# A change to a kernel

A Trainium2 kernel in raw Bass. Each change is traced through the code before it is run; then its result is given, and at the end why.

## The inputs

The reference program's inputs, by name, type and shape:

~~~text
L0_attn_x: float32 [4, 512, 128]
L0_attn_w_qkv: float32 [384, 128]
L0_attn_b_qkv: float32 [384]
L0_attn_w_out: float32 [128, 128]
L0_attn_b_out: float32 [128]
L0_ffn_Wg: float32 [128, 8]
L0_ffn_W1: float32 [8, 128, 256]
L0_ffn_b1: float32 [8, 256]
L0_ffn_W2: float32 [8, 256, 128]
L0_ffn_b2: float32 [8, 128]
L0_c: float32 [4, 128]
L0_wmod: float32 [128, 768]
L1_attn_Wq: float32 [128, 128]
L1_attn_Wk: float32 [128, 128]
L1_attn_Wv: float32 [128, 128]
L1_attn_Wo: float32 [128, 128]
L1_attn_bo: float32 [128]
L1_attn_betas: float32 [1, 4, 1, 1]
L1_attn_mem: float32 [4, 32, 32]
L1_attn_z: float32 [4, 32, 1]
L1_ffn_Wqkv: float32 [6, 128, 3072]
L1_ffn_q_scale: float32 [6, 64]
L1_ffn_k_scale: float32 [6, 64]
L1_ffn_Wo: float32 [6, 1024, 128]
L1_ffn_ln_g: float32 [6, 128]
L1_ffn_ln_b: float32 [6, 128]
L1_ffn_W1: float32 [6, 128, 682]
L1_ffn_b1: float32 [6, 682]
L1_ffn_W2: float32 [6, 341, 128]
L1_ffn_b2: float32 [6, 128]
L1_c: float32 [4, 128]
L1_wmod: float32 [128, 768]
~~~

## The kernel

This version passes the check below. Parts that the changes do not touch are left out, as marked.

~~~python
import math
from contextlib import ExitStack
import numpy as np
import concourse.bass as bass
from concourse import mybir
F32 = mybir.dt.float32
F32R = mybir.dt.float32r
BF16 = mybir.dt.bfloat16
ALU = mybir.AluOpType
ACT = mybir.ActivationFunctionType
AX = mybir.AxisListType
P = 128
B = 4
S = 512
T = S // P
# ... lines 16 to 20 left out
DEPTH, HL, DL, WIN = 6, 16, 64, 32
INNER = HL * DL
PAIRS = HL // 2
# ... lines 24 to 26 left out
GW = 32
G = P // GW
# ... lines 29 to 80 left out
def build(nc, ins, out):
    ctx = ExitStack()
    with ctx:
# ... lines 84 to 99 left out
        bst = sb("bst", [P, 2, 2, G])
# ... lines 101 to 115 left out
        QstB = nc.alloc_sbuf_tensor_at("QstB", [P, G, S], F32R, offset=wqkv_at)
        KstB = nc.alloc_sbuf_tensor_at("KstB", [P, G, S], F32R, offset=wqkv_at + 4 * G * S)
        wqkv = sb("wqkv", [P, 3, INNER])
        w_lo = nc.alloc_sbuf_tensor_at("w_lo", [P, 3, INNER], F32R, offset=wqkv_at)
        w_hi = (sb("wq_hi", [P, INNER], F32R), sb("wk_hi", [P, INNER], F32R),
                nc.alloc_sbuf_tensor_at("wv_hi", [P, INNER], F32R, offset=biases_at))
        assert here() >= wqkv_at + 8 * G * S
        wo_at = here()
        VhB = nc.alloc_sbuf_tensor_at("VhB", [P, T, H0, PADH], F32, offset=wo_at)
        wo = sb("wo", [P, PAIRS, P])
# ... lines 126 to 130 left out
        qks = sb("qks", [P, 2, DEPTH + 1, DL])
        lcol = sb("lcol", [P, DEPTH, 9])
# ... lines 133 to 150 left out
        slab = sb("slab", [P, (2 * G + 2) * S])
        Qst = nc.alloc_sbuf_tensor_at("Qst", [P, G, S], F32R, offset=slab_at)
        Kst = nc.alloc_sbuf_tensor_at("Kst", [P, G, S], F32R, offset=slab_at + 4 * G * S)
        Qm = nc.alloc_sbuf_tensor_at("Qm", [P, 2, S], F32R, offset=slab_at + 8 * G * S)
# ... lines 155 to 173 left out
        wst = a.take(2 * 2 * G, P).rearrange("p (k j g) r -> p k j g r", k=2, j=2)
# ... lines 175 to 220 left out
        ra = a.take(2, 2 * INNER).rearrange("p r (k n) -> p r k n", k=2)
        rb = a.take(2, INNER)
        sq = a.take(2, S)
        Vt = a.take(2, INNER)
# ... lines 225 to 231 left out
        spare = a.take(3, INNER)
        spare_lo = nc.alloc_sbuf_tensor_at("w_loB", [P, 3, INNER], F32R, offset=spare_at)
        spare_hi = tuple(nc.alloc_sbuf_tensor_at(f"w{n_}_hiB", [P, INNER], F32R,
                                                 offset=arena_at + 4 * (a.at + k_ * INNER))
                         for k_, n_ in enumerate("qkv"))
        a.take(3, INNER)
# ... lines 238 to 242 left out
        W_IN = (wqkv, spare)
        W_LO = (w_lo, spare_lo)
        W_HI = (w_hi, spare_hi)
# ... lines 246 to 249 left out
        V2 = slab[:, 0:G * INNER].rearrange("p (b w f) -> p b w f", b=2, w=G)
        On = slab[:, G * INNER:(G + 1) * INNER]
# ... lines 252 to 265 left out
        ld_q, ld_k, ld_v, ld_wo, ld_ff = sem("ld_q"), sem("ld_k"), sem("ld_v"), sem("ld_wo"), sem("ld_ff")
# ... lines 267 to 295 left out
        wh_ok, wl_ok = (sem("wq_h"), sem("wk_h"), sem("wv_h")), (sem("wq_l"), sem("wk_l"), sem("wv_l"))
        pj_mm, sq_ev, rot_ev, ss_ok, qk_rdy, v_cp = (
            sem("pj_mm"), sem("sq_ev"), sem("rot_ev"), sem("ss_ok"), sem("qk_rdy"), sem("v_cp"))
        qk_tr, qk_cp, sc_mm, t_sub, e_exp, ri_ok = (
            sem("qk_tr"), sem("qk_cp"), sem("sc_mm"), sem("t_sub"), sem("e_exp"), sem("ri_ok"))
# ... lines 301 to 333 left out
        def wait(eng, s_, v_):
            if v_ > 0:
                eng.wait_ge(s_, v_)
        block = ctx.enter_context(nc.Block())
        N_CONST = []
        NB = DEPTH * B
# ... lines 340 to 342 left out
        class Slot:
            def __init__(self, l, b, t):
# ... lines 345 to 347 left out
                first, last = l == 0, l == DEPTH
                self.later = 0 < l < DEPTH
# ... lines 350 to 360 left out
                self.ahead = None if last or (b == B - 1 and l == DEPTH - 1) else (b + 1) % B * S
# ... lines 362 to 364 left out
        def run_slots(slot):
            for l in range(DEPTH):
# ... lines 367 to 377 left out
        def _(sp):
            def load(dst, src, late=0):
                sp.dma_start(dst, src, allow_slow_non_contiguous=True).then_inc((ld_const, ld_mid, ld_late)[late], 16)
                N_CONST.append(late)
            x_v = ins["L0_attn_x"].rearrange("b (t p) k -> b p t k", p=P)
            def load_x(b):
                sp.dma_start(rows(b), x_v[b]).then_inc(ld_x[b], 16)
            load(ident[:, :], ins["ident"])
            load_x(0)
            for k in range(2):
                load(cT[:, k, :], ins[f"L{k}_c"].rearrange("b k -> k b"))
            for k in range(2):
                load(wmod[:, k, :], ins[f"L{k}_wmod"])
            load(wnat[:, 0:3, :], ins["L0_attn_w_qkv"].rearrange("(a n) k -> n a k", a=3))
            for k, n in enumerate(("L0_attn_w_out", "L1_attn_Wq", "L1_attn_Wk", "L1_attn_Wv", "L1_attn_Wo")):
                load(wnat[:, 3 + k, :], ins[n])
            load(beta[:, 0, :], ins["L1_attn_betas"].rearrange("a h b c -> (a h b c)").partition_broadcast(P))
            sp.wait_ge(zeroed, 1)
            for j in range(2):
                for c in range(3):
                    load(bst[c * GW:(c + 1) * GW, 0, j, :],
                         ins["L0_attn_b_qkv"][j * P:(j + 1) * P].rearrange("(g r) -> r g", g=G), 1)
            load(bv[:, :], ins["L0_attn_b_qkv"][2 * P:3 * P].partition_broadcast(P), 1)
            load(bout[:, 0:1], ins["L0_attn_b_out"].unsqueeze(1), 1)
            load(bout[:, 1:2], ins["L1_attn_bo"].unsqueeze(1), 1)
            load(hm[:, :], ins["hm"], 1)
            load(alibi, ins["alibi"], 1)
            for b in range(1, B):
                load_x(b)
            load(wg[:, :], ins["L0_ffn_Wg"], 2)
            load(mw1, ins["L0_ffn_W1"].rearrange("e k h -> k e h"), 2)
            load(mw2, ins["L0_ffn_W2"].rearrange("e (c k) n -> k e c n", c=2), 2)
            for c in range(2):
                load(mb1[:, :, c], ins["L0_ffn_b1"][:, c * P:(c + 1) * P].rearrange("e k -> k e"), 2)
            load(mb2[:, :], ins["L0_ffn_b2"], 2)
            load(rev[:, :, :], ins["rev"], 2)
            load(causal, ins["causal"], 2)
            sp.wait_ge(zeroed, 3)
            for h in range(H1):
                load(memz[h * D1:(h + 1) * D1, h * D1:(h + 1) * D1], ins["L1_attn_mem"][h], 2)
                load(memz[h * D1:(h + 1) * D1, P + h:P + h + 1], ins["L1_attn_z"][h], 2)
            load(wmask[:, :, :], ins["wmask"], 2)
            load(rot[:, :, :, :], ins["rot"], 2)
            load(qks[:, 0, 0:DEPTH, :], ins["L1_ffn_q_scale"].partition_broadcast(P), 2)
            load(qks[:, 1, 0:DEPTH, :], ins["L1_ffn_k_scale"].partition_broadcast(P), 2)
            for k, n in enumerate(("L1_ffn_ln_g", "L1_ffn_ln_b", "L1_ffn_b2")):
                load(lcol[:, :, k], ins[n].rearrange("l k -> k l"), 2)
            for k, (o, n) in enumerate(CH):
                for part_ in range(2):
                    load(lcol[0:n, :, 3 + 3 * part_ + k],
                         ins["L1_ffn_b1"][:, part_ * DI + o:part_ * DI + o + n].rearrange("l k -> k l"), 2)
            w_v = ins["L1_ffn_Wo"].rearrange("l (p k) n -> l k p n", k=P)
            def qkv_piece(l, k, i):
                r = slice(i * GW, (i + 1) * GW)
# ... lines 432 to 440 stand in the diff
                sp.dma_start(w1[:, :], ins["L1_ffn_W1"][l:l + 1].rearrange("a k n -> (a k) n")
                             ).then_inc(ld_w1, 16)
            def ff_weights(l):
                wait(sp, w2_mm, l * B)
                for k, (o, n) in enumerate(CH):
# ... lines 446 to 452 stand in the diff
                for u in range(2):
                    f = slice(u * S, (u + 1) * S)
                    for w in range(1, G):
                        sp.dma_start(V2[u * DL:(u + 1) * DL, t % 2, w, :],
                                     Vt[(w - 1) * WIN:(w + 1) * WIN, t % 2, f]).then_inc(v2_in[t % 2], 16)
                    sp.dma_start(V2[u * DL + WIN:(u + 1) * DL, t % 2, 0, :], Vt[0:WIN, t % 2, f]
                                 ).then_inc(v2_in[t % 2], 16)
                    if t > 0:
                        sp.dma_start(V2[u * DL:u * DL + WIN, t % 2, 0, :], Vt[P - WIN:P, 1 - t % 2, f]
# ... lines 462 to 478 stand in the diff
                sp.wait_ge(s_ev, b + 1)
                sp.dma_start(gate_mem[b], sT[0:NE, :]).then_inc(gate_out, 16)
                if b == 0:
                    sp.wait_ge(pv_done, B * H0 // 4)
                if b >= 2:
                    sp.wait_ge(m_sc, (b - 1) * NE)
                sp.wait_ge(gate_out, b * 16 + 16)
                for n in range(TURNED, NE):
                    sp.dma_start(gate_rows[:, b % 2, n - TURNED, :], gate_mem[b, n].partition_broadcast(P)
                                 ).then_inc(gate_in[n], 16)
            for b in range(B):
                gate_spread(b)
            sp.wait_ge(scores, B * H0 * T + 3 * H1 * T)
            for k in range(3):
# ... lines 493 to 499 stand in the diff
            run_slots(slot)
            windows(TZ, T - 1)
            out_v = out.rearrange("b (t p) k -> b p t k", p=P)
            for b in range(B):
                sp.wait_ge(f_cp, b + 1)
                sp.dma_start(out_v[b], fout[:, b, :].rearrange("p (t k) -> p t k", k=P)).then_inc(st_out, 16)
            sp.wait_ge(st_out, 16 * B)
        n_const, n_mid, n_late = (16 * N_CONST.count(k) for k in range(3))
        def places(k):
            return (H0, H1)[k], k * B * H0, k * B * H0 * T, k * B * H0 // 4
        def made(k, b):
            return (k * B + b) * 2 * G
        @block.tensor
        def _(pe):
            def mm(o, l, r, start=True, stop=True, **k):
                return nc.tensor.matmul(o, l, r, start=start, stop=stop, **k)
            def tp(o, i):
                return nc.tensor.transpose(o, i, ident[0:i.shape[0], 0:i.shape[0]])
            def norm_in(sems, bank, src):
                for t in range(T):
                    last = tp(bank[:, t * P:(t + 1) * P], src[:, t * P:(t + 1) * P])
                last.then_inc(sems[0], 1)
            def norm_back(sems, bank, k):
                pe.wait_ge(sems[3], k + 1)
                for t in range(T):
                    last = tp(bank[:, t * P:(t + 1) * P], xn[:, t, :])
                last.then_inc(sems[4], 1)
            def ln_in_(m, b):
                norm_in(LNA, NORM_BANKS[m, b][0], X(b))
            def ln_back_(m, b):
                norm_back(LNA, NORM_BANKS[m, b][1], NORM_AT[m, b])
            def normed(m, b):
                pe.wait_ge(ln_out, NORM_AT[m, b] + 1)
            def x_turn(b, bank):
                pe.wait_ge(ld_x[b], 16)
                for t in range(T):
                    last = tp(bank[:, t * P:(t + 1) * P], rows(b)[:, t, :])
                last.then_inc(x_tr, 1)
            pe.wait_ge(ld_const, n_const)
            for g in range(2):
                for k in range(4):
                    last = tp(tr[:, g, k * P:(k + 1) * P], wnat[:, 4 * g + k, :])
                last.then_inc(set_tr, 1)
            x_turn(0, sc[:, 1])
            pe.wait_ge(silu_d, 1)
            for k in range(2):
                for j in range(6):
# ... lines 547 to 557 left out
            def stack_banks(k, b, lo, hi):
                for i in range(lo, hi):
# ... lines 560 to 562 left out
            def stacked(k, b):
                pe.wait_ge(st_lo, made(k, b) + 2 * G)
# ... lines 565 to 600 left out
            def weigh(k, g, i, lo, hi):
                nh = places(k)[0]
                for j in range(lo, hi):
                    for r in range(4):
                        h, q = 4 * g + r, slice(32 * r, 32 * r + 32)
# ... lines 606 to 610 left out
            def heads(k, h0, h1, each):
                nh, hb, sbs, gb = places(k)
                for h in range(h0, h1 + 2):
# ... lines 614 to 619 left out
                    for i in range(T):
                        if h < h1:
# ... lines 622 to 626 left out
                            mm(SBANK[n % 3][:, 0:(i + 1) * P], q_[:, i * P:(i + 1) * P],
                               KS[s_][:, hl // (nh // G), 0:(i + 1) * P]).then_inc(scores, 1)
# ... lines 629 to 652 left out
            def first_layer(h):
# ... lines 654 to 656 left out
                if b < B - 1:
# ... lines 658 to 669 left out
                    for f, i in enumerate(FILL.get(r, ())):
                        if f == 0:
                            pe.wait_ge(st_lo, made(0, b + 1) + i)
                        else:
                            wait(pe, o_tok, h // 4 - 1)
# ... lines 675 to 864 left out
            def project(g, t, c):
                low_, high_ = W_LO[g // (T * B) % 2], W_HI[g // (T * B) % 2]
                if c < 2:
                    wait(pe, v_cp, g * 2 - 1 + c)
                else:
                    pe.wait_ge(rot_ev, g * 4 + c - 1)
                x_, w_ = slice(t * P, (t + 1) * P), slice(c % 2 * S, (c % 2 + 1) * S)
# ... lines 872 to 874 left out
                mm(pj[:, c % 2], xs_lo[:, x_], high_[k][:, w_], start=False).then_inc(pj_mm, 1)
            def turn_rows(rows, done, ready, first, second):
                pe.wait_ge(ready, first)
                for pr in range(PAIRS):
                    if pr == PAIRS // 2 and second > first:
                        pe.wait_ge(ready, second)
                    for u in range(2):
                        r = slice(u * DL, (u + 1) * DL)
                        last = nc.tensor.transpose(tr[:, u, pr * DL:(pr + 1) * DL], rows(r, pr), ident[r, r])
                        if pr == PAIRS - 1:
                            last.then_inc(done, 1)
            def turn(g, t, j):
                pe.wait_ge(qk_rdy, g * 2 + j // 2 + 1)
                for u in range(4):
                    pr = 4 * (j % 2) + u
                    last = tp(tr[:, j % 2, u * P:(u + 1) * P], ra[:, t % 2, j // 2, pr * P:(pr + 1) * P])
                last.then_inc(qk_tr, 1)
            def turn_both(g, t, k):
                turn_rows(lambda r, pr: ra[r, t % 2, k, pr * P:(pr + 1) * P], qk_tr, qk_rdy, g * 2 + k + 1,
                          g * 2 + k + 1)
            def turn_probs(g, j):
                for u in range(4):
                    pr = 4 * j + u
                    last = tp(tr[:, j, u * P:(u + 1) * P], Ex[:, 2 * pr:2 * pr + 2, :])
                last.then_inc(e_tr, 1)
            def turn_out(g):
                turn_rows(lambda r, pr: On[r, pr * P:(pr + 1) * P], on_tr, on_ok, g * 2 + 1, g * 2 + 2)
            def window_scores(g, t, i):
# ... lines 903 to 905 left out
                for pr in range(4 * i, 4 * i + 4):
                    for u in range(2):
                        d = slice(u * DL, (u + 1) * DL)
                        for w in range(G):
                            last = mm(sc[w * WIN:(w + 1) * WIN, u, pr * 2 * WIN:(pr + 1) * 2 * WIN],
                                      qT[d, pr, w * WIN:(w + 1) * WIN],
                                      kT[d, pr, t % 2 * P + w * WIN:t % 2 * P + (w + 2) * WIN],
                                      start=False, stop=True, skip_group_check=True)
                if i == 1:
                    last.then_inc(sc_mm, 1)
            def values(n, g, t, i):
                pe.wait_ge(pt_cp, g * 2 + 1 + i)
                pe.wait_ge(v2_in[t % 2], windowed(g))
                wait(pe, on_ok, g * 2)
                for pr in range(4 * i, 4 * i + 4):
                    for u in range(2):
                        d = slice(u * DL, (u + 1) * DL)
                        for w in range(G):
                            q = slice(w * WIN, (w + 1) * WIN)
                            last = mm(oo[q, u, pr * DL:(pr + 1) * DL], PT[d, pr, q],
                                      V2[d, t % 2, w, pr * DL:(pr + 1) * DL], skip_group_check=True)
# ... lines 927 to 937 left out
            def slot(s_):
# ... lines 939 to 953 left out
                    if d_:
                        pe.wait_ge(pt_cp, (g - 1) * 2)
                    else:
                        pe.wait_ge(qk_cp, (g - 1) * 4 + 2)
                    turn_both(g - 1, t - 1, 1)
                def probs():
                    pe.wait_ge(e_exp, g - 1)
                    for j in range(2):
                        if c_:
                            pe.wait_ge(qk_cp, (g - 1) * 4 + j + 1)
                        else:
                            pe.wait_ge(o_cp, (g - 3) * 2 + j + 1)
                        turn_probs(g - 2, j)
                def values_(i):
                    if i == 0 and s_.mw is not None:
                        pe.wait_ge(y_att, s_.mw * T + s_.iw + 1)
                    if i == 0 and t == 0 and m2 is not None:
                        pe.wait_ge(lnb_out, m2 + 1)
                    if i == 0 and 1 <= t < 3 and m2 is not None:
                        pe.wait_ge(up_cp, m2 * 4 + 2 * t)
                    if i == 0 and t == 3 and m2 is not None:
                        pe.wait_ge(ff_ev, gated(m2, 2))
                    values(n2, g - 2, t2, i)
                def out_():
                    if c_:
                        pe.wait_ge(qk_cp, g * 4)
                    else:
                        pe.wait_ge(pt_cp, (g - 1) * 2)
                    turn_out(g - 2)
                def wo_quarter(m, i):
                    pe.wait_ge(o_cp, (m * T + i + 1) * 2)
                    tok, held = slice(i * P, (i + 1) * P), slice(i % 2 * P, (i % 2 + 1) * P)
                    for p_ in range(PAIRS):
                        last = mm(oo[:, 1, tok], wo[:, p_, :], oT[:, p_, held], start=(p_ == 0),
                                  stop=(p_ == PAIRS - 1))
                    last.then_inc(wo_mm, 1)
                def ff_down(m):
                    pe.wait_ge(ff_ev, gated(m, 2))
                    pe.wait_ge(ff_early, m + 1)
                    if b == 2:
                        pe.wait_ge(ld_ff, s_.l2 * 48 + 48)
                    pe.wait_ge(t_sub, g - 1)
                    for k, (o, w) in enumerate(CH):
                        last = mm(sc[:, 0], w2[0:w, k, :], fa[0:w, k, :], start=(k == 0), stop=(k == FFC - 1))
                    last.then_inc(w2_mm, 1)
                if b == 0 and t == 0:
                    pe.wait_ge(wl_ok[0], l + 1)
# ... lines 1001 to 1007 stand in the diff
                        pe.wait_ge(gelu_ev, gated(m2, 2))
                    wait(pe, on_ok, g * 2 - 4)
                    wo_quarter(s_.mw, s_.iw)
                if t == 3 and m1 is not None:
                    pe.wait_ge(t_sub, g - 1)
                    pe.wait_ge(xs_part, m1 * T + T)
                    norm_in(LNB, LNB_BANKS[0], xsF)
                queries(1)
                if g > 0:
                    crossing(g, 1)
                if g == 1:
                    turn_both(0, 0, 0)
                if t == 3 and m2 is not None:
                    ff_down(m2)
                if d_:
                    probs()
                if b == 0 and t == 0:
                    pe.wait_ge(wl_ok[1], l + 1)
                project(g, t, 2)
                if g == 0:
                    crossing(g, 1)
                if g == 2:
                    pe.wait_ge(y_in, B + 1)
                if d_:
                    values_(0)
                project(g, t, 3)
                crossing(g, 2)
                if c_:
                    turn_k()
                if d_:
                    values_(1)
                if b == 0 and t == 0:
                    pe.wait_ge(wl_ok[2], l + 1)
                project(g, t, 4)
                if g == 1:
                    pe.wait_ge(zeroed, 10)
                if c_:
                    window_scores(g - 1, (t - 1) % T, 0)
                if d_:
                    out_()
                if t < 3 and m2 is not None:
                    if b == 2 and t == 0:
                        pe.wait_ge(w1_l, s_.l2 + 1)
                    if t == 0:
                        pe.wait_ge(hb_h, m2 + 1)
                    pe.wait_ge(on_ok, g * 2 - 2)
                    ff_up(m2, t, oo)
# ... lines 1055 to 1067 left out
            def last_out_project(lo, hi):
                tok = slice(lo * P, hi * P)
                for p_ in range(PAIRS):
                    held = oT[:, p_, P:2 * P] if lo == 1 else oT_last[:, p_, :]
                    last = mm(oo[:, 0 if lo == 1 else 1, tok], wo[:, p_, :], held, start=(p_ == 0),
                              stop=(p_ == PAIRS - 1))
# ... lines 1074 to 1126 left out
        def _(ve):
# ... lines 1128 to 1138 left out
            def ln_apply(sems, bank, k):
                ve.wait_ge(sems[2], k + 1)
                for t in range(T):
                    last = v.tensor_scalar(xn[:, t, :], bank[:, t * P:(t + 1) * P], mv[:, t, 0:1],
                                           rstd[:, t:t + 1], ALU.subtract, ALU.mult)
# ... lines 1144 to 1190 left out
            for j in (GA, GB, 6 + GA, 6 + GB):
                ins_ = v.tensor_scalar(gsgn[:, :, j], modT[:, :, j], 0.0, 2.0, ALU.is_ge, ALU.mult)
            ch.do(ins_)
            for j in (GA, GB, 6 + GA, 6 + GB):
                ins_ = v.tensor_scalar(gneg[:, :, j], modT[:, :, j], -1.0, 0.25, ALU.mult, ALU.max)
            ch.do(ins_)
            for j in (GA, GB, 6 + GA, 6 + GB):
                ins_ = v.tensor_tensor(modT[:, :, j], modT[:, :, j], gneg[:, :, j], ALU.max)
            ch.do(ins_)
            for j in (GA, GB, 6 + GA, 6 + GB):
                ins_ = v.scalar_tensor_tensor(out=modT[:, :, j], in0=gsgn[:, :, j], scalar=-1.0,
                                              in1=modT[:, :, j], op0=ALU.add, op1=ALU.mult)
            ch.do(ins_)
            ve.sem_inc(mod_ok, 1)
            def low(k, b, i, bank):
                g_, j = i // 2, i % 2
                q = slice((j + 1) * GW, (j + 2) * GW)
                dst = (QS, KS)[j][(b + k) % 2][q, g_, :]
                ve.wait_ge(st_hi, made(k, b) + i + 1)
                v.scalar_tensor_tensor(out=dst, in0=bank[q], scalar=bst[q, k, j, g_:g_ + 1],
                                       in1=dst, op0=ALU.add, op1=ALU.subtract).then_inc(st_lo, 1)
            def value_rows(k, b, bank):
# ... lines 1213 to 1216 left out
                if k == 0:
                    for t in range(T):
                        ins_ = v.tensor_tensor(dst[:, t, :, 0:d], src[:, t],
                                               bv[:, :].rearrange("p (h d) -> p h d", d=d), ALU.add)
                else:
                    ins_ = v.tensor_copy(dst[:, :, 0:H1, :], src)
                ins_.then_inc(v_ev, 1)
            def stack_banks(k, b, lo, hi):
                for i in range(lo, hi):
# ... lines 1226 to 1233 left out
            def memory(b, banks):
                ve.wait_ge(mem_mm, b + 1)
                for t in range(T):
                    z = (t % 2) * (P + H1) + P
                    ins_ = v.tensor_scalar(den[:, t, :], banks[t // 2][:, z:z + H1], 1e-6, None, ALU.add)
                ch.do(ins_)
# ... lines 1240 to 1242 left out
                for t in range(T):
                    z = (t % 2) * (P + H1)
                    ins_ = v.tensor_tensor(
# ... lines 1246 to 1248 left out
                ins_.then_inc(am_ok, 1)
            def mix(b):
# ... lines 1251 to 1253 left out
                for t in range(T):
                    ins_ = v.tensor_tensor(o[:, t], o[:, t],
                                           beta[:, 2, :].unsqueeze(2).broadcast_to([P, H1, D1]), ALU.mult)
                ch.do(ins_)
# ... lines 1258 to 1264 left out
            def group_out(k, g):
# ... lines 1266 to 1268 left out
                s_ = slice(4 * g % (2 * H0), 4 * g % (2 * H0) + 4)
# ... lines 1270 to 1316 left out
            def first_layer(h):
# ... lines 1318 to 1320 left out
                if b < B - 1:
# ... lines 1322 to 1324 left out
                    for f, i in enumerate(FILL.get(r, ())):
# ... lines 1326 to 1346 left out
            def route_in(b, bank):
# ... lines 1348 to 1350 left out
                v.tensor_tensor(R[0], lg, wide(0), ALU.subtract).then_inc(lg_sub, 1)
# ... lines 1352 to 1482 left out
            def table_rows(l, dst):
                for k in range(2):
                    qv = qks[:, k, l:l + 1, :]
                    v.tensor_tensor(dst[:, 2 * k], rot[:, 2 * k], qv.broadcast_to([P, T, DL]), ALU.mult)
                    for u in range(2):
                        h_ = slice(u * DL // 2, (u + 1) * DL // 2)
                        o_ = slice((1 - u) * DL // 2, (2 - u) * DL // 2)
# ... lines 1490 to 1500 left out
            def rotate(g, t, c):
                k, hf = c // 2, c % 2
                wait(ve, sum_ok, g * 2 + k - 1)
# ... lines 1504 to 1509 left out
                co = slice(hf * S, (hf + 1) * S)
# ... lines 1511 to 1520 left out
            def clamp(g, k):
                ve.wait_ge(ss_ok, g * 4 + 2 * k + 2)
                wait(ve, qk_rdy, g * 2 - 2 + k + 1)
                v.tensor_reduce(rr[:, k, :], ss[:, k, :, :], AX.X, ALU.max).then_inc(r_ok, 1)
            def soft1(g):
                ve.wait_ge(sc_mm, g + 1)
# ... lines 1527 to 1529 left out
                v.tensor_tensor(Tm.rearrange("p (a u) b -> p u a b", u=2),
                                sc[:, :, :].rearrange("p u (a b) -> p u a b", b=2 * WIN),
                                mx.rearrange("p (u a) -> p u a", u=2).unsqueeze(3)
                                .broadcast_to([P, 2, PAIRS, 2 * WIN]), ALU.subtract).then_inc(t_sub, 1)
# ... lines 1534 to 1539 left out
            def weighted(g):
                ve.wait_ge(ri_ok, g + 1)
                wait(ve, on_tr, g * 2)
                ve.wait_ge(o_mm, g + 1)
                for i in range(2):
                    a_ = slice(i * PAIRS // 2, (i + 1) * PAIRS // 2)
# ... lines 1546 to 1549 left out
            def weights_low(l, k):
                ve.wait_ge(wh_ok[k], l + 1)
                v.tensor_tensor(w_lo[:, k, :], wqkv[:, k, :], w_hi[k][:, :], ALU.subtract).then_inc(wl_ok[k], 1)
# ... lines 1553 to 1557 left out
            def slot(s_):
                l, b, t, n, g = s_.l, s_.b, s_.t, s_.n, s_.g
                new, c_, d_, m1, m2 = s_.new, s_.c_, s_.d_, s_.m1, s_.m2
                def shifted_attention():
                    part = YT[:, s_.yw:s_.yw + P]
                    lo, h_ = s_.iw * P, P // 2
                    n_ = min(P, S - 1 - lo)
# ... lines 1565 to 1567 left out
                    v.tensor_tensor(xsF[0:h_, lo:lo + P], oo[0:h_, 1, lo:lo + P], part[0:h_, :], ALU.add)
                    v.tensor_tensor(xsF[h_:P, lo + 1:lo + 1 + n_], oo[h_:P, 1, lo:lo + n_], part[h_:P, 0:n_],
# ... lines 1570 to 1576 left out
                wait(ve, qk_tr, (g - 2) * 4 + 2)
# ... lines 1578 to 1605 left out
                wait(ve, qk_tr, (g - 2) * 4 + 4)
                rotate(g, t, 2)
                if g == 0:
                    weights_low(l, 2)
# ... lines 1610 to 1625 left out
            def final_sum(b):
                if b == 0:
                    ve.wait_ge(sum_ok, NTILE * 2)
                ve.wait_ge(y_ff, (DEPTH - 1) * B + b + 2)
# ... lines 1630 to 1635 left out
            def last_attention(lo, hi):
                b = (B - 1) * S
                part = YT[:, b + lo * P:b + hi * P]
                ve.wait_ge(wo_mm, MZ * T + lo + 1)
                v.tensor_tensor(part, oo[:, 0 if lo == 1 else 1, lo * P:hi * P], part, ALU.add).then_inc(y_att, 1)
# ... lines 1641 to 1675 left out
        def _(ac):
# ... lines 1677 to 1698 left out
            def stack_banks(k, b, lo, hi):
                for i in range(lo, hi):
# ... lines 1701 to 1742 left out
            def first_layer(h):
# ... lines 1744 to 1746 left out
                if b < B - 1:
                    if r == 2:
                        norm_end("A", b + 1)
                    for f, i in enumerate(FILL.get(r, ())):
# ... lines 1751 to 1786 left out
            def second_layer():
# ... lines 1788 to 1802 left out
                def ending(h):
# ... lines 1804 to 1807 left out
                    if h == 16:
                        weights_high(0, 0)
# ... lines 1810 to 1813 left out
                        weights_high(0, 1)
                        weights_high(0, 2)
# ... lines 1816 to 1827 left out
            def shifted(dst, y, lo, hi):
                act(dst[0:hp, lo:hi], y[0:hp, lo:hi], ACT.Copy)
                a_ = max(lo, 1)
                return act(dst[hp:P, a_:hi], y[hp:P, a_ - 1:hi - 1], ACT.Copy)
            def weights_high(l, k):
                ac.wait_ge(LD_W[k], (l + 1) * G * 16)
                act(W_HI[l % 2][k][:, :], W_IN[l % 2][:, k, :], ACT.Copy).then_inc(wh_ok[k], 1)
# ... lines 1835 to 1842 left out
            def square(g, c):
                ac.wait_ge(pj_mm, g * 6 + c + 1)
                act(sq[:, c % 2], pj[:, c % 2], ACT.Square).then_inc(sq_ev, 1)
            def copy_v(g, t, c):
                ac.wait_ge(pj_mm, g * 6 + c + 5)
# ... lines 1848 to 1863 left out
            def mask(g, t):
                wait(ac, t_sub, g)
                act(sc[:, :, :].rearrange("p u (a b) -> p (u a) b", b=2 * WIN),
                    wmask[:, 1 if t == 0 else 0, :].unsqueeze(1).broadcast_to([P, HL, 2 * WIN]), ACT.Copy
                    ).then_inc(masked, 1)
            def take_probs(g, j):
                ac.wait_ge(e_tr, g * 2 + j + 1)
                if j == 0:
                    wait(ac, o_mm, g)
                act(PT[:, 4 * j:4 * j + 4, :], tr[:, j].rearrange("p (a b) -> p a b", b=P), ACT.Copy
                    ).then_inc(pt_cp, 1)
            def take_out(g, t, j, dst=oT):
                ac.wait_ge(on_tr, g * 2 + j + 1)
                act(dst[:, :, t % 2 * P + j * DL:t % 2 * P + (j + 1) * DL], tr[:, j].rearrange("p (a b) -> p a b", b=DL),
                    ACT.Copy).then_inc(o_cp, 1)
            def up_high(l):
                ac.wait_ge(ld_w1, l * 16 + 16)
                act(w1_hi[:, :], w1[:, :], ACT.Copy).then_inc(w1_h, 1)
            def hidden_high(m):
                ac.wait_ge(lnb_out, m + 1)
                act(hB_hi[:, :], hB, ACT.Copy).then_inc(hb_h, 1)
            def take_up(m, k, bank):
                ac.wait_ge(w1_mm, m * FFC + k + 1)
                act(ge[:, k, :], bank[:, 1], ACT.Identity, bias=LC(m, 6 + k)).then_inc(up_cp, 1)
                act(fa[:, k, :], bank[:, 0], ACT.Identity, bias=LC(m, 3 + k)).then_inc(up_cp, 1)
            def gelu_early(m):
                ac.wait_ge(up_cp, m * 4 + 4)
                act(ge[:, 0:2, :], ge[:, 0:2, :], ACT.Gelu).then_inc(ge_early, 1)
            def gelu(m, k, bank):
                w = CH[k][1]
                ac.wait_ge(w1_mm, m * FFC + k + 1)
                act(ge[0:w, k, :], bank[0:w, 1], ACT.Gelu, bias=LC(m, 6 + k, w)).then_inc(gelu_ev, 1)
            def slot(s_):
                l, b, t, n, g = s_.l, s_.b, s_.t, s_.n, s_.g
                new, c_, d_, m1, m2 = s_.new, s_.c_, s_.d_, s_.m1, s_.m2
                g2, t2 = g - 2, (t - 2) % T
                wait(ac, ss_ok, g * 4 - 1)
                square(g, 0)
                if g > 0:
                    copy_v(g - 1, (t - 1) % T, 1)
                if d_:
                    ac.wait_ge(t_sub, g - 1)
                    wait(ac, e_tr, g2 * 2)
                    wait(ac, sm_ok, g2)
                    act(Ex, Tm, ACT.Exp, scale=8.0).then_inc(e_exp, 1)
                if t == 3:
                    inverse_root(g - 1, 1)
                wait(ac, ss_ok, g * 4)
                square(g, 1)
                if g > 0:
                    crossing(g, 1)
# ... lines 1915 to 1922 stand in the diff
                ac.wait_ge(ss_ok, g * 4 + 1)
                square(g, 2)
                if g == 0:
                    crossing(g, 1)
                if c_ and t < 3:
                    mask(g - 1, (t - 1) % T)
                if t == 3:
                    inverse_root(g, 0)
                if c_ and t == 3:
                    if m2 is not None:
                        ac.wait_ge(y_ff, m2 + 2)
                    if m1 is not None:
                        ac.wait_ge(lnb_norm, m1 + 1)
                    mask(g - 1, (t - 1) % T)
                ac.wait_ge(ss_ok, g * 4 + 2)
                square(g, 3)
                if c_:
                    take_qk_part(g - 1, (t - 1) % T, 2)
                    take_qk_part(g - 1, (t - 1) % T, 3)
                if t < 3:
                    inverse_root(g, 0)
                if s_.ahead is not None and t == 1:
                    if l > 0 or b == B - 1:
                        ac.wait_ge(y_ff, n + 1 - B + 2)
                    ac.wait_ge(pj_mm, n * (6 * T) + 6)
                    shifted(xs_hi, YT[:, s_.ahead:s_.ahead + S], 0, P).then_inc(xs_h, 1)
                if t == 2 and m2 is not None:
                    function_tables(GELU_SET)
                    gelu_early(m2)
                if b == 1 and t == 3:
                    up_high(l)
                if t == 0:
                    wait(ac, pj_mm, n * (6 * T))
                    shifted(xs_hi, YT[:, s_.y0:s_.y0 + S], P, S).then_inc(xs_h, 1)
                if g >= 2:
                    ac.wait_ge(v2_in[(t - 1) % 2], windowed(g - 1))
                    ac.wait_ge(v2_in[t % 2], windowed(g - 2))
                copy_v(g, t, 0)
                if d_:
                    wait(ac, wo_mm, g2 - 1)
                    take_out(g2, t2, 0)
                    take_out(g2, t2, 1)
                if t < 2 and m2 is not None:
                    if t == 0:
                        wait(ac, ff_early, m2)
                        wait(ac, w2_mm, m2)
                    take_up(m2, t, oo)
# ... lines 1970 to 2012 left out
        def _(gp):
            p_ = nc.gpsimd
            ch = Chain(gp, pool_c)
            p_.memset(bst[:, :, :, :], 0.0).then_inc(zeroed, 1)
            p_.memset(memz[:, :], 0.0).then_inc(zeroed, 1)
            p_.memset(lcol[:, :, :], 0.0).then_inc(zeroed, 1)
            ch.do(p_.memset(half_neg[:, :], -0.5))
            def power(sems, k):
                gp.wait_ge(sems[7], k + 1)
                p_.tensor_scalar(rstd[:, :], mv[:, :, 1], 1.0, EPS, ALU.mult, ALU.add).then_inc(sems[1], 1)
                gp.wait_ge(sems[1], k + 1)
                p_.tensor_tensor(rstd[:, :], rstd[:, :], half_neg[:, 0:T], ALU.pow).then_inc(sems[2], 1)
            def mask_heads():
                for h in range(B * H0):
                    b, hl = divmod(h, H0)
                    if hl == 2 and b < B - 1:
                        power(LNA, NORM_AT["A", b + 1])
                    if hl == 10 and b >= 1:
                        power(LNA, NORM_AT["B", b - 1])
                    g_ = hl // (H0 // G)
                    gp.wait_ge(st_lo, made(0, b) + 2 * g_ + 1)
                    if h >= 2:
                        gp.wait_ge(scores, (h - 1) * T)
                    p_.tensor_scalar(Qm[:, h % 2, :], QS[b % 2][:, g_, :], hm[:, hl % (H0 // G):hl % (H0 // G) + 1],
                                     1.0, ALU.mult, ALU.mult).then_inc(q_masked, 1)
            power(LNA, 0)
            gp.wait_ge(ld_mid, n_mid)
            mask_heads()
            for area in (xs_hi[:, 0:1].bitcast(F32), xs_lo[:, 0:1].bitcast(F32), xsF[:, 0:1],
                         qks[:, :, DEPTH, :]):
                p_.memset(area, 0.0).then_inc(zeroed, 1)
            for i in range(NORM_AT["B", B - 1], len(NORMS) - 2):
                power(LNA, i)
            gp.wait_ge(scores, B * (H0 + H1) * T)
            p_.memset(V2, 0.0).then_inc(zeroed, 1)
            def add_parts(g, t, k):
                gp.wait_ge(rot_ev, g * 4 + 2 * k + 2)
                r_ = ra[:, t % 2, k, :]
                p_.tensor_tensor(r_, r_, rb[:, k, :], ALU.add).then_inc(sum_ok, 1)
            def newton(g, k):
                gp.wait_ge(pow_ok, g * 2 + k + 1)
                p_.tensor_tensor(rl[:, k, :], rs[:, k, :], rs[:, k, :], ALU.mult).then_inc(newt, 1)
                gp.wait_ge(newt, g * 8 + 4 * k + 1)
                p_.tensor_tensor(rl[:, k, :], rl[:, k, :], rr[:, k, :], ALU.mult).then_inc(newt, 1)
                gp.wait_ge(newt, g * 8 + 4 * k + 2)
                p_.tensor_scalar(rl[:, k, :], rl[:, k, :], -0.5, 1.5, ALU.mult, ALU.add).then_inc(newt, 1)
                gp.wait_ge(newt, g * 8 + 4 * k + 3)
                p_.tensor_tensor(rs[:, k, :], rs[:, k, :], rl[:, k, :], ALU.mult).then_inc(newt, 1)
            def scaled(g, t, k):
                gp.wait_ge(sum_ok, g * 2 + k + 1)
                gp.wait_ge(newt, g * 8 + 4 * k + 4)
                r3 = ra[:, t % 2, k, :].rearrange("p (h d) -> p h d", d=DL)
                p_.tensor_tensor(r3, r3, rs[:, k, :].unsqueeze(2).broadcast_to([P, HL, DL]), ALU.mult
                                 ).then_inc(qk_rdy, 1)
            def low_half(k, y, lo, hi):
                gp.wait_ge(xs_h, k)
                hp = P // 2
                p_.tensor_tensor(xs_lo[0:hp, lo:hi], y[0:hp, lo:hi], xs_hi[0:hp, lo:hi], ALU.subtract
                                 ).then_inc(xs_m, 1)
                gp.wait_ge(xs_m, k)
                a_ = max(lo, 1)
# ... lines 2074 to 2083 stand in the diff
            def gate_early(m):
                gp.wait_ge(ge_early, m + 1)
                p_.tensor_tensor(fa[:, 0:2, :], fa[:, 0:2, :], ge[:, 0:2, :], ALU.mult).then_inc(ff_early, 1)
            def hidden_low(m):
                gp.wait_ge(hb_h, m + 1)
                p_.tensor_tensor(hB_lo[:, :], hB, hB_hi[:, :], ALU.subtract).then_inc(hb_l, 1)
            def tables(l):
                wait(gp, rot_ev, (l - 1) * (T * B) * 4)
                dst = RT[l % 2]
                for k in range(2):
                    qv = qks[:, k, l:l + 1, :]
                    p_.tensor_tensor(dst[:, 2 * k], rot[:, 2 * k], qv.broadcast_to([P, T, DL]), ALU.mult)
                    for u in range(2):
                        h_ = slice(u * DL // 2, (u + 1) * DL // 2)
                        o_ = slice((1 - u) * DL // 2, (2 - u) * DL // 2)
                        last = p_.tensor_tensor(dst[:, 2 * k + 1, :, h_], rot[:, 2 * k + 1, :, h_],
                                                qks[:, k, l:l + 1, o_].broadcast_to([P, T, DL // 2]), ALU.mult)
                last.then_inc(tabs, 1)
            def slot(s_):
                l, b, t, n, g = s_.l, s_.b, s_.t, s_.n, s_.g
                if t == 3 and s_.m1 is not None:
                    power(LNB, s_.m1)
                if g > 0:
                    newton(g - 1, 1)
# ... lines 2108 to 2114 stand in the diff
                    low_half(n * 2 + 2, YT[:, s_.y0:s_.y0 + S], P, S)
                if s_.ahead is not None and t == 1:
# ... lines 2117 to 2126 stand in the diff
                if b == 1 and t == 3:
                    up_low(l)
                if g == 0:
                    power(LNA, NORM_AT["D", 2])
            weights_low(0, 0)
            weights_low(0, 1)
            gp.wait_ge(wl_ok[0], 1)
            low_half(1, YT[:, 0:S], 0, P)
            gp.wait_ge(pv_done, B // 2 * 10)
            p_.memset(kT[:, :, 0:WIN], 0.0).then_inc(zeroed, 1)
            p_.memset(ss[:, :, :, 1], 1e-24).then_inc(zeroed, 1)
            run_slots(slot)
            newton(TZ, 1)
            scaled(TZ, T - 1, 1)
            hidden_low(MY)
            power(LNB, MZ)
            hidden_low(MZ)
_INS = ['L0_attn_x', 'L0_attn_w_qkv', 'L0_attn_b_qkv', 'L0_attn_w_out', 'L0_attn_b_out', 'L0_ffn_Wg',
        'L0_ffn_W1', 'L0_ffn_b1', 'L0_ffn_W2', 'L0_ffn_b2', 'L0_c', 'L0_wmod', 'L1_attn_Wq', 'L1_attn_Wk',
        'L1_attn_Wv', 'L1_attn_Wo', 'L1_attn_bo', 'L1_attn_betas', 'L1_attn_mem', 'L1_attn_z',
        'L1_ffn_Wqkv', 'L1_ffn_q_scale', 'L1_ffn_k_scale', 'L1_ffn_Wo', 'L1_ffn_ln_g', 'L1_ffn_ln_b',
        'L1_ffn_W1', 'L1_ffn_b1', 'L1_ffn_W2', 'L1_ffn_b2', 'L1_c', 'L1_wmod']
def kernel(**inputs):
    import concourse.bacc as _bacc
    from concourse.bass_utils import run_bass_kernel_spmd as _run
    nc = _bacc.Bacc("TRN2", target_bir_lowering=False, num_devices=1)
    arrays, aps = {}, {}
    for name, a in [(n, inputs[n]) for n in _INS] + list(shape_constants().items()):
        a = np.ascontiguousarray(a)
        arrays[f"in_{name}"] = a
        aps[name] = nc.dram_tensor(f"in_{name}", a.shape, mybir.dt.from_np(a.dtype), kind="ExternalInput").ap()
    out = nc.dram_tensor("out_x", (B, S, P), F32, kind="ExternalOutput").ap()
    build(nc, aps, out)
    r = _run(nc, [arrays], core_ids=[0])
    return r.results[0]["out_x"]
~~~

## The check

Each version is built for the chip and then run in the instruction-level simulator with its race detector on. The run must end, and the outputs must be finite and agree with the reference within bounds. A version can fail by a data race, a semaphore race, a deadlock, NaN or inf, wrong values, a read of memory that it has not written, or a refusal by the build. The simulator fills memory that was never written with NaN and refuses most reads of bytes that still belong to an earlier tile.

## Change 1, to the kernel above

~~~diff
--- before.py
+++ after.py
@@ -432,9 +432,10 @@
                 sp.dma_start(W_IN[l % 2][r, k, :],
                              ins["L1_ffn_Wqkv"][l:l + 1, r, k * INNER:(k + 1) * INNER]
                              .rearrange("a k n -> (a k) n")).then_inc(LD_W[k], 16)
-            def wo_weights(l):
+            def wo_piece(l, i):
                 wait(sp, wo_mm, l * (T * B))
-                sp.dma_start(wo[:, :, :], w_v[l:l + 1].rearrange("a k p n -> (a k) p n")
+                pr = slice(2 * i, 2 * i + 2)
+                sp.dma_start(wo[:, pr, :], w_v[l:l + 1, :, pr, :].rearrange("a k p n -> (a k) p n")
                              ).then_inc(ld_wo, 16)
             def up_weights(l):
                 wait(sp, w1_mm, l * B * FFC)
@@ -446,7 +447,7 @@
                     sp.dma_start(w2[0:n, k, :],
                                  ins["L1_ffn_W2"][l:l + 1, o:o + n, :].rearrange("a k n -> (a k) n")
                                  ).then_inc(ld_ff, 16)
-            EARLY = 2
+            PIECES = {0: (0,), 1: (1, 2), 2: (3,), **{i: (i + 1,) for i in range(T - 1, 3 * G - 1)}}
             def windows(g, t):
                 sp.wait_ge(v_cp, g * 2 + 2)
                 wait(sp, o_mm, g - 1)
@@ -462,17 +463,19 @@
                                      ).then_inc(v2_in[t % 2], 16)
             def slot(s_):
                 l, b, t, g = s_.l, s_.b, s_.t, s_.g
-                i = g - l * (T * B) - EARLY
-                if l < DEPTH - 1 and 0 <= i < 3 * G:
-                    wait(sp, pj_mm, l * (T * B) * 6)
-                    sp.wait_ge(sc_mm, g - 1)
-                    qkv_piece(l + 1, i // G, i % G)
-                if s_.later and b == 0 and t == 2:
-                    wo_weights(l)
+                if l < DEPTH - 1:
+                    for i in PIECES.get(b * T + t, ()):
+                        wait(sp, pj_mm, l * (T * B) * 6)
+                        wait(sp, sc_mm, g - 1)
+                        qkv_piece(l + 1, i // G, i % G)
                 if s_.later and b == 1 and t == 3:
                     up_weights(l)
                 if s_.c_:
                     windows(g - 1, (t - 1) % T)
+                if s_.later and b == 0 and t == 2:
+                    for i in range(G):
+                        sp.wait_ge(pj_mm, g * 6 + 2 + i)
+                        wo_piece(l, i)
                 if s_.later and b == 1 and t == 3:
                     ff_weights(l)
             def gate_spread(b):
@@ -493,7 +496,8 @@
                 for i in range(G):
                     qkv_piece(0, k, i)
             sp.wait_ge(pv_done, B // 2 * 10)
-            wo_weights(0)
+            for i in range(G):
+                wo_piece(0, i)
             up_weights(0)
             ff_weights(0)
             sp.wait_ge(zeroed, 8)
@@ -1001,7 +1005,7 @@
                 queries(0)
                 if s_.mw is not None:
                     if b == 0 and t == 3:
-                        pe.wait_ge(ld_wo, l * 16 + 16)
+                        pe.wait_ge(ld_wo, (l + 1) * G * 16)
                     if 1 <= t < 3 and m2 is not None:
                         pe.wait_ge(up_cp, m2 * 4 + 2 * t - 1)
                     if t == 3 and m2 is not None:
@@ -1915,8 +1919,8 @@
                 if g == 1:
                     take_qk_part(0, 0, 0)
                     take_qk_part(0, 0, 1)
-                if t == 1 and b > 0 and l < DEPTH - 1:
-                    weights_high(l + 1, b - 1)
+                if t == 3 and b < 3 and l < DEPTH - 1:
+                    weights_high(l + 1, b)
                 if d_:
                     take_probs(g2, 0)
                     take_probs(g2, 1)
@@ -2074,10 +2078,15 @@
                 p_.tensor_tensor(xs_lo[hp:P, a_:hi], y[hp:P, a_ - 1:hi - 1], xs_hi[hp:P, a_:hi], ALU.subtract
                                  ).then_inc(xs_l, 1)
                 gp.wait_ge(xs_l, k)
-            def weights_low(l, k):
+            def weights_low(l, k, lo=0, hi=INNER):
                 gp.wait_ge(wh_ok[k], l + 1)
-                p_.tensor_tensor(W_LO[l % 2][:, k, :], W_IN[l % 2][:, k, :], W_HI[l % 2][k][:, :], ALU.subtract
-                                 ).then_inc(wl_ok[k], 1)
+                ins_ = p_.tensor_tensor(W_LO[l % 2][:, k, lo:hi], W_IN[l % 2][:, k, lo:hi], W_HI[l % 2][k][:, lo:hi],
+                                        ALU.subtract)
+                if hi == INNER:
+                    ins_.then_inc(wl_ok[k], 1)
+            def weights_quarter(l, b, i):
+                if b > 0 and l < DEPTH - 1:
+                    weights_low(l + 1, b - 1, i * INNER // 4, (i + 1) * INNER // 4)
             def up_low(l):
                 gp.wait_ge(w1_h, l + 1)
                 p_.tensor_tensor(w1_lo[:, :], w1[:, :], w1_hi[:, :], ALU.subtract).then_inc(w1_l, 1)
@@ -2108,7 +2117,13 @@
                     scaled(g - 1, (t - 1) % T, 1)
                 if t == 0 and s_.m2 is not None:
                     hidden_low(s_.m2)
+                if t == 2:
+                    weights_quarter(l, b, 1)
                 add_parts(g, t, 0)
+                if t == 1:
+                    weights_quarter(l, b, 0)
+                if t == 2:
+                    weights_quarter(l, b, 2)
                 newton(g, 0)
                 scaled(g, t, 0)
                 if t == 0:
@@ -2117,10 +2132,10 @@
                     low_half(n * 2 + 3, YT[:, s_.ahead:s_.ahead + S], 0, P)
                 if b == B - 1 and t == 1 and l < DEPTH - 1:
                     tables(l + 1)
-                if t == 1 and b > 0 and l < DEPTH - 1:
-                    weights_low(l + 1, b - 1)
                 if g == 1:
                     power(LNA, NORM_AT["D", 3])
+                if t == 3:
+                    weights_quarter(l, b, 3)
                 add_parts(g, t, 1)
                 if t == 2 and s_.m2 is not None:
                     gate_early(s_.m2)
~~~

### Trace

1. Hunks in order.
   - `wo_weights` becomes `wo_piece(l, i)`, which loads two of the eight pair slots of `wo` and adds 16 to `ld_wo`.
   - `EARLY` becomes `PIECES`, a map from slot in layer to qkv pieces.
   - SP `slot` issues the qkv pieces earlier, under `wait` instead of `sp.wait_ge`. The wo loads move behind `windows` and behind `pj_mm`.
   - The opening load of `wo` becomes four pieces.
   - PE waits for `(l + 1) * G * 16` on `ld_wo`.
   - ACT `weights_high(l + 1, b)` moves to `t == 3 and b < 3`.
   - Pool `weights_low` gets a column range, and `weights_quarter` spreads it over t = 1, 2, 2, 3.

2. Coverage of `wo`. With G = 4, i = 0..3 gives `pr` = 0:2, 2:4, 4:6, 6:8. PAIRS = HL // 2 = 8, so all is written. The source slice `w_v[l:l+1, :, pr, :]` has shape (1,128,2,128) and rearranges to (128,2,128), equal to the destination. Four pieces add 64 a layer: layer 0 ends at 64, layer 1 at 128, layer 5 at 384. PE asks 64, 128, 384. The Trainium skill's DMA page says only the full count means that all data landed; each PE target is the sum of every increment issued so far, so no early subset can meet it.

3. Does a new piece overwrite `wo` under a reader? For l = 1, `wait(sp, wo_mm, 16)` needs sixteen `wo_quarter` calls. PE's `ld_wo` wait sits at t = 3 of b = 0, the first quarter of the new layer, so the last old quarter falls in slot 18 (t = 2). The load is also issued in SP slot 18. The increment is on the last matmul of the quarter, so the reads are over. Closed by `wait(sp, wo_mm, l * (T * B))`.

4. Can the wo waits hang? At g = 18 SP waits `pj_mm` for 110, 111, 112, 113, which projects 1 to 4 of slot 18 supply. `project` there needs `v_cp` and `rot_ev`; `values` in slot 18 needs `v2_in` of tile 16, issued in SP slot 17. ACT's `copy_v(g, t, 0)` needs `windowed(g - 1)`, tile 17, and `windows(17, ...)` now stands before the wo waits in SP slot 18. That call waits `v_cp` 36, from ACT's `copy_v(g - 1, ..., 1)` at the start of its slot 18. No cycle is visible. PE then waits `ld_wo` 128 in slot 19, after the projects that release the pieces.

5. `PIECES` by hand: slot 0 has 0; slot 1 has 1, 2; slot 2 has 3; `range(3, 11)` gives slot 3 piece 4 up to slot 10 piece 11. Twelve pieces, each once. k = 0 is pieces 0..3 (done by slot 2), k = 1 is 4..7 (slots 3..6), k = 2 is 8..11 (slots 7..10). ACT reads at slots 3, 7 and 11, waiting `LD_W[k]` for (l + 2) * 64, which is layer 0's 64 plus 64 per layer through l + 1. It matches, and every awaited piece is issued in an earlier SP slot.

6. Does the earlier piece strike live data for l ≥ 1? `w_lo` sits at `wqkv_at` and `spare_lo` at `spare_at`, so loading `W_IN[(l+1)%2]` destroys the low weights of layer l - 1. SP first waits `pj_mm` ≥ l * 96. For l = 1, g = 16, that is 16 slots of six projects, and the increment is on the matmul reading `high_`, the last of its project; the skill's TensorE page says matmuls complete in program order. The old low weights are done with. `W_HI` is overwritten only after `LD_W`, which follows that same wait. At slot 0 the wait depends on PE ending slot 15, which needs windows issued by SP slot 15 or earlier; no cycle.

7. Layer 0 is different: `wait(sp, pj_mm, 0)` does nothing, and `wait(sp, sc_mm, g - 1)` is void for g = 0 and 1. Before, the first piece had `sc_mm` ≥ 1. Pieces 0, 1 and 2 now write `spare` with neither wait. Which older tensor might share that arena range? The arena layout and reset lines are left out. What still guards: SP has passed `pv_done` ≥ 20, `scores` ≥ B*H0*T + 3*H1*T and `zeroed` ≥ 8. The eighth memset is `V2`, issued after `scores` ≥ B*(H0+H1)*T. So all score matmuls are finished. The code's uses of `pv_done` (B*H0 // 4 for the first layer, 20 before reusing `VhB`) fit 20 being the end of both attentions, with the head counts unprinted.

8. What remains unfinished then is the tail: mix, output projection and the D norms, seen in `power(LNA, NORM_AT["D", 3])` at g = 1 and `y_in` at g = 2. Only a tail tensor placed over `spare` would race. The slots themselves already write `ra` and `sq`, also arena buffers, at g = 0 while that tail runs. This does not prove disjointness for `spare`, and the printed code names no tail buffer there. A residual risk stays.

9. Pool quarters. At b = 1, k = 0: t = 1 columns 0:256, t = 2 256:512 and 512:768, t = 3 768:1024; all INNER = 1024 covered. Each call waits `wh_ok[k]` ≥ l + 2, raised by ACT in slot 4k + 3, before slot 4k + 5. ACT's whole read of `W_IN` precedes the in-place subtraction, and source and target columns coincide. Only `hi == INNER` increments. Does that cover the first three? The skill says each Q7 core starts an instruction after finishing its share of the previous one and completion needs all eight, so the last quarter's completion covers the earlier quarters on the same partitions. The full-width calls keep their increment by the default `hi=INNER`.

10. PE's use: `wl_ok[2]` for layer l + 1 is raised at slot 15 of layer l, and PE waits l + 2 before project 4 of the next slot. Pool at slot 15 needs `wh_ok[2]` from slot 11 and nothing later than that. `wl_ok` counts stay one per layer and k. Operands are SBUF only, so Pool is legal.

11. Weighing: counts, coverage and order close on printed lines. The riskiest new access is the unguarded layer 0 write into `spare` at slots 0 and 1; the lines holding it are `sp.wait_ge(pv_done, B // 2 * 10)` and `sp.wait_ge(zeroed, 8)`. No printed line shows a live tenant there. The forecast is a pass, with a data race on that region as the alternative.

Verdict before the run: it passes the check (chance of passing: 69 in 100).

### Result

The version failed with a semaphore race.

~~~text
SemaphoreRace: SP (I-190) increments semaphore 107:ld_q from 64 to 80 and is not ordered after Activation (I-38677)'s wait for it >= 64, which can be met by SP (I-168) (incremented it to 16), SP (I-169) (incremented it to 32), SP (I-170) (incremented it to 48), SP (I-171) (incremented it to 64) and also by SP (I-169) (incremented it to 32), SP (I-170) (incremented it to 48), SP (I-171) (incremented it to 64) and this update: on hardware the wait may pass after either.
~~~

## Trying a fix

The message sets SP's update of `ld_q` from 64 to 80 against Activation's wait for 64. The 64 is layer 0's four pieces at 16 each, awaited by `weights_high(0, 0)`; the fifth increment is layer 1's piece 0. `PIECES` issues it in slot 0, where `wait(sp, pj_mm, l * (T * B) * 6)` and `wait(sp, sc_mm, g - 1)` both have no positive count, so neither waits. `pv_done` and `zeroed` do not order it after that wait or the four loads. Step 7 saw the void waits only as a memory risk. Before, the first piece waited for `sc_mm` 1. A repair must order piece 0 after Activation's wait. `pj_mm` 1 does: PE's first project follows `wl_ok[0]`, which follows `wh_ok[0]`. Pieces 1 to 3 inherit it; `ld_k` and `ld_v` pieces follow `sc_mm` waits.

~~~diff
--- before.py
+++ after.py
@@ -466,5 +466,5 @@
                 if l < DEPTH - 1:
                     for i in PIECES.get(b * T + t, ()):
-                        wait(sp, pj_mm, l * (T * B) * 6)
+                        sp.wait_ge(pj_mm, max(1, l * (T * B) * 6))
                         wait(sp, sc_mm, g - 1)
                         qkv_piece(l + 1, i // G, i % G)
~~~

In layer 0 each piece now follows the first project, hence Activation's wait on `ld_q`; later layers keep their count. That project needs nothing from SP's slots, since `windows` is not called in slot 0, so no cycle appears. The remaining risk is a tail tensor placed over `spare` or the second high weights in unprinted lines, which the first fault may have hidden. The new wait also orders more of the tail, so a pass is likelier. Chance of passing: 77 in 100.

The patched version passed the check.

The pass confirms that ordering layer 0's early pieces behind the first project removes the reported race and that no second fault shows; the patched version was not run on a chip. The patch cures the fault but adds more order than the reported race needs: piece 0 also waits for Pool's low half and the project. The try's claim that a repair must order piece 0 after Activation's wait was too strict, since order after the four counted increments is enough too. For that race, an SP wait before piece 0 for 1 on `wh_ok[0]`, or for 64 on `ld_q`, would also do. The printed lines do not show whether `spare` is free that early. Placing tenants over `spare` was a guess at left-out lines.

## Why change 1 failed

An increment outside a wait's count that can stand in for a counted one must be ordered after that wait or after the increments it counted; when DMAs in flight share a semaphore, a later one can fill an earlier one's count. Before, `EARLY = 2` held the piece behind `window_scores`, which PE reaches only after `wl_ok[0]`. On a chip ACT could convert rows of `wqkv` not yet landed; not run.

The trace in hindsight. Step 5 stopped too early. It found that ACT's targets equal the piece totals and wrote "It matches, and every awaited piece is issued in an earlier SP slot". A matching total does not prove which loads made it, and the step never asked whether a later piece could be issued while ACT's wait for layer 0 was still open.

Step 7 had the needed fact, that both waits are void for g = 0 and 1, but tested only memory overlap with `spare`. The guards it listed do not order the increment: the eighth `zeroed` is the `V2` memset, which Pool issues before `weights_low(0, 0)`, and neither it nor `pv_done` follows `wh_ok[0]` in the printed lines. Pieces 1 and 2 in slot 1 had the same gap; in the patched version they follow piece 0's wait in SP's order. Step 8's list of what was unfinished left out ACT's wait on `ld_q` and the four loads, so its "Only a tail tensor placed over `spare` would race" was false.

Step 2 cited the full-count rule and applied it to `ld_wo` alone. Step 11's "counts, coverage and order close on printed lines" was therefore false, and its alternative, a data race on `spare`, was not the fault reported. Step 10's "nothing later than that" holds only for the quarter's own wait: in Pool's program order the quarter in slot 15 also stands behind that slot's `rot_ev` and `newt` waits, which did not decide the result.

To carry over. When a change issues a later load on a shared DMA semaphore earlier, check for every wait whose count leaves the load out that the load is ordered after that wait, or after the completion of the loads which the wait counts; being issued after them is not enough, since its increments can stand in for a load that has not landed. Evaluate guards such as `wait(sp, sc_mm, g - 1)` at the first slots, where they may emit nothing.
